# A change to a kernel

A Trainium2 kernel in Tile. Each change is traced through the code before it is run; then its result is given, and at the end why.

## The kernel

This version passes the check below.

~~~python
from collections import deque
from contextlib import ExitStack
import concourse.bass as bass
import concourse.tile as tile
from concourse import mybir
from concourse.bass import ts
from concourse._compat import with_exitstack
F32 = mybir.dt.float32
F32R = mybir.dt.float32r
U8 = mybir.dt.uint8
AF = mybir.ActivationFunctionType
ALU = mybir.AluOpType
PSUM = bass.MemoryType.PSUM
@with_exitstack
def lstm_ffn(ctx: ExitStack, tc: tile.TileContext, x, cond, wx_d, wh_d, b_d, k0_d, k1_d, k2_d, s0_d, s1_d, s2_d, out):
    nc = tc.nc
    P = 128
    N, T, D = x.shape
    H = cond.shape[1]
    G = 4 * H
    NQ = 4
    HQ = H // NQ
    F0 = k0_d.shape[1]
    F1 = k1_d.shape[1]
    FC0, FC1 = F0 // P, F1 // P
    NM = G // P
    SB = 16
    NB = T // SB
    TB = SB * N
    SH = 4
    PER_STEP = 12
    LAG = SB + 1
    WARM_UP = 9
    const = ctx.enter_context(tc.tile_pool(name="const", bufs=1))
    xpool = ctx.enter_context(tc.tile_pool(name="x", bufs=4))
    gpool = ctx.enter_context(tc.tile_pool(name="xg", bufs=NB))
    apool = ctx.enter_context(tc.tile_pool(name="act", bufs=24))
    hpool = ctx.enter_context(tc.tile_pool(name="hist", bufs=2))
    cell = ctx.enter_context(tc.tile_pool(name="cell", bufs=2))
    upool = ctx.enter_context(tc.tile_pool(name="bits", bufs=4))
    ps_g = ctx.enter_context(tc.tile_pool(name="ps_g", bufs=2, space=PSUM))
    ps_f = ctx.enter_context(tc.tile_pool(name="ps_f", bufs=4, space=PSUM))
    ps_o = ctx.enter_context(tc.tile_pool(name="ps_o", bufs=2, space=PSUM))
    ctx.enter_context(tc.manual_schedule())
    def act(shape, dtype, name):
        return apool.tile(shape, dtype, tag="act", name=name)
    xq = {}
    def load_x(i, half, engines):
        t = xq[i, half] = xpool.tile([P, SB // 2, HQ], F32, tag="x", name=f"x{i}_{half}")
        t0 = i * SB + half * (SB // 2)
        for q in range(NQ):
            engines[q % len(engines)].dma_start(
                out=t[q * N : (q + 1) * N], in_=x[:, t0 : t0 + SB // 2, ts(q, HQ)]
            )
    small = const.tile([P, 96], F32, name="small")
    b_raw, bias, warm = small[:, :32], small[:, 32:64], small[:, 64:66]
    nc.vector.memset(b_raw, 0.0)
    nc.vector.memset(warm, 0.0)
    wh = const.tile([P, 2, G], F32, name="wh")
    w0 = const.tile([P, 2, F0], F32R, name="w0")
    w1 = const.tile([P, FC0, F1], F32R, name="w1")
    w2 = const.tile([P, 2, FC1, P], F32R, name="w2")
    idle = const.tile([P, 512], mybir.dt.bfloat16, name="idle")
    nc.vector.memset(idle, 0.0)
    wx_rows = wx_d.rearrange("(q b j) g -> q j b g", q=NQ, b=2)
    wx_first = [act([P, 2, H], F32, f"wx_{g}") for g in range(2)]
    wx_rest = gpool.tile([P, 2, 2 * H], F32, tag="xg", name="wx_rest")
    wxf = wx_first + [wx_rest[:, :, ts(g, H)] for g in range(2)]
    def rows(t, q):
        return t[q * 32 : (q + 1) * 32]
    load_x(0, 0, [nc.sync, nc.scalar])
    for q in range(NQ):
        engine = (nc.sync, nc.scalar)[q % 2]
        engine.dma_start(out=rows(wx_first[0], q), in_=wx_rows[q, :, :, :H])
    load_x(0, 1, [nc.sync])
    for q in range(NQ):
        nc.scalar.dma_start(out=rows(wx_first[1], q), in_=wx_rows[q, :, :, ts(1, H)])
    nc.scalar.activation(warm[:, 1:], warm[:, :1], AF.Sigmoid)
    b_rows = b_d.rearrange("(g q b j) -> q g b j", g=4, q=NQ, b=2)
    for q in range(NQ):
        nc.sync.dma_start(out=b_raw[q * 32 : q * 32 + NM], in_=b_rows[q])
    for q in range(NQ):
        nc.sync.dma_start(out=rows(wx_rest, q), in_=wx_rows[q, :, :, 2 * H :])
    wh_rows = wh_d.rearrange("(q b j) g -> q j b g", q=NQ, b=2)
    for q in range(NQ):
        nc.sync.dma_start(out=rows(wh, q), in_=wh_rows[q])
    load_x(1, 0, [nc.sync])
    h_first = const.tile([P, HQ], F32, name="h_first")
    for q in range(NQ):
        nc.sync.dma_start(out=rows(h_first, q), in_=cond[:, ts(q, HQ)])
    load_x(1, 1, [nc.sync])
    scales = []
    for i, s_d in enumerate((s0_d, s1_d, s2_d)):
        s = const.tile([P, 1], F32, name=f"s{i}")
        nc.gpsimd.dma_start(out=s, in_=s_d.partition_broadcast(P))
        scales.append(s)
    k0_rows = k0_d.rearrange("(s q b j) g -> s q j b g", s=2, q=NQ, b=2)
    k0_bits = []
    for i in range(2):
        t = act([P, 2, F0], U8, f"k0_{i}")
        for q in range(NQ):
            nc.gpsimd.dma_start(out=rows(t, q), in_=k0_rows[i, q])
        k0_bits.append(t)
    sgn2, nsgn2, nsgn = [], [], []
    for i, s in enumerate(scales[:2]):
        g2 = const.tile([P, 1], F32, name=f"sgn2_{i}")
        nc.gpsimd.tensor_scalar(g2, s, 0.0, 4.0, ALU.is_ge, ALU.mult)
        nc.gpsimd.tensor_scalar(g2, g2, -2.0, 0.0, ALU.add, ALU.add)
        gn2 = const.tile([P, 1], F32, name=f"nsgn2_{i}")
        nc.gpsimd.tensor_scalar(gn2, g2, -1.0, 0.0, ALU.mult, ALU.add)
        gn = const.tile([P, 1], F32, name=f"nsgn_{i}")
        nc.gpsimd.tensor_scalar(gn, g2, -0.5, 0.0, ALU.mult, ALU.add)
        sgn2.append(g2)
        nsgn2.append(gn2)
        nsgn.append(gn)
    total = const.tile([P, 1], F32, name="total")
    nc.gpsimd.tensor_tensor(total, scales[0], sgn2[0], ALU.mult)
    nc.gpsimd.tensor_tensor(total, total, scales[1], ALU.mult)
    nc.gpsimd.tensor_tensor(total, total, sgn2[1], ALU.mult)
    nc.gpsimd.tensor_tensor(total, total, scales[2], ALU.mult)
    minus1 = const.tile([P, 1], F32, name="minus1")
    nc.gpsimd.memset(minus1, -1.0)
    k1_rows = k1_d.rearrange("(k p) f -> k p f", p=P)
    k2_rows = k2_d.rearrange("(k p) f -> p k f", p=P)
    bits = {}
    def load_bits(i):
        if i >= FC0 + 2:
            return
        t = bits[i] = upool.tile([P, 1024], U8, tag="bits", name=f"bits{i}")
        if i < FC0:
            nc.sync.dma_start(out=t, in_=k1_rows[i])
        else:
            nc.sync.dma_start(out=t.rearrange("p (k f) -> p k f", k=4), in_=k2_rows[:, ts(i - FC0, 4), :])
    def make_w0(k, half):
        cols = ts(half, F0 // 2)
        tmp = act([P, F0 // 2], F32, f"w0t{k}{half}")
        nc.scalar.activation(tmp, k0_bits[0][:, k, cols], AF.Identity, scale=sgn2[0])
        nc.vector.scalar_tensor_tensor(
            w0[:, k, cols], k0_bits[1][:, k, cols], nsgn2[0], tmp, ALU.mult, ALU.add
        )
    def make_w1(k):
        nc.scalar.activation(w1[:, k, :], bits[k], AF.Identity, bias=nsgn[1], scale=sgn2[1])
        load_bits(4 + k)
    def make_w2(k, m):
        nc.scalar.activation(
            w2[:, m, ts(k, 4)].rearrange("p k (q j) -> p k q j", q=NQ),
            bits[FC0 + k].rearrange("p (k q m j) -> p m k q j", k=4, q=NQ, m=2)[:, m],
            AF.Identity,
            bias=minus1,
            scale=2.0,
        )
    xT = {}
    def turn_x(i, half):
        full = act([P, SB // 2, 2, N], F32, f"xT{i}_{half}")
        nc.vector.transpose(
            full.rearrange("p t b n -> p (t b n)"), xq[i, half].rearrange("p t j -> p (t j)")
        )
        xT[i, half] = full
    wx = []
    def order_wx(g, copy):
        t = act([P, 2, 2, P], F32, f"wxo{g}")
        for k in range(2):
            copy(
                t[:, k].rearrange("p b (q j) -> p b q j", q=NQ),
                wxf[g][:, k, :].rearrange("p (q b j) -> p b q j", q=NQ, b=2),
            )
        wx.append(t)
    xg = {}
    def x_block(i):
        xg[i] = gpool.tile([P, SB, G // NQ], F32, tag="xg", name=f"xg{i}")
        side = 2 if i == 0 else 1
        for m0 in range(0, NM, side):
            ps = [ps_f.tile([P, 2, SB // 2, N], F32, tag="pf", name=f"px{i}_{m0 + j}") for j in range(side)]
            for half in range(2):
                for j in range(side):
                    g, b = divmod(m0 + j, 2)
                    for k in range(2):
                        nc.tensor.matmul(
                            ps[j][:, half],
                            wx[g][:, k, b, :],
                            xT[i, half][:, :, k, :],
                            start=(k == 0),
                            stop=(k == 1),
                            skip_group_check=True,
                        )
                        if k == 0:
                            yield 2
                    if half:
                        finish_x(i, m0 + j, ps[j])
                    yield 2
    def finish_x(i, m, p):
        out_t = xg[i]
        tmp = act([P, TB], F32, f"xb{i}_{m}")
        def turn(out_t=out_t, m=m, tmp=tmp):
            nc.vector.transpose(out_t[:, :, ts(m, 32)], tmp.rearrange("p (t n) -> p t n", n=N))
        def add_bias(m=m, p=p, tmp=tmp, turn=turn):
            nc.scalar.activation(
                tmp, p.rearrange("p h t n -> p (h t n)"), AF.Identity, bias=bias[:, m : m + 1]
            )
            on_vector(turn)
        on_scalar(add_bias)
    vector_queue, scalar_queue = deque(), deque()
    late = [False]
    def on_vector(f):
        vector_queue.append(f)
    def on_scalar(f):
        if late[0]:
            scalar_queue.append(f)
        else:
            f()
    def flush_vector(n=None):
        while vector_queue and n != 0:
            vector_queue.popleft()()
            n = None if n is None else n - 1
    wh_q = wh.rearrange("p k (g q j) -> p k q g j", g=4, q=NQ)
    hist, hparts = {}, {}
    def gates_from_h(t, hT):
        g = ps_g.tile([P, 4, HQ], F32, tag="gates", name=f"gates{t}")
        for k in range(2):
            for q in range(NQ):
                nc.tensor.matmul(
                    g[q * N : (q + 1) * N],
                    hT[:, k, :],
                    wh_q[:, k, q],
                    start=(k == 0),
                    stop=(k == 1),
                    skip_group_check=True,
                )
        return g
    def cell_step(t, g, c):
        a = cell.tile([P, 4, HQ], F32, tag="a", name=f"a{t}")
        nc.vector.tensor_tensor(
            a.rearrange("p g j -> p (g j)"), g.rearrange("p g j -> p (g j)"), xg[t // SB][:, t % SB, :], ALU.add
        )
        flush_vector()
        sig = cell.tile([P, 3, HQ], F32, tag="sig", name=f"sig{t}")
        nc.scalar.activation(sig, a[:, 0:3, :], AF.Sigmoid)
        cand = cell.tile([P, HQ], F32, tag="cand", name=f"cand{t}")
        nc.scalar.activation(cand, a[:, 3, :], AF.Tanh)
        while scalar_queue:
            scalar_queue.popleft()()
        kept = cell.tile([P, HQ], F32, tag="kept", name=f"kept{t}")
        nc.vector.tensor_mul(kept, sig[:, 1, :], c)
        new = cell.tile([P, HQ], F32, tag="new", name=f"new{t}")
        nc.vector.tensor_mul(new, sig[:, 0, :], cand)
        c = cell.tile([P, HQ], F32, tag="c", name=f"c{t}")
        nc.vector.tensor_add(c, kept, new)
        th = cell.tile([P, HQ], F32, tag="th", name=f"th{t}")
        nc.scalar.activation(th, c, AF.Tanh)
        h = cell.tile([P, HQ], F32, tag="h", name=f"h{t}")
        nc.vector.tensor_mul(h, sig[:, 2, :], th)
        i, s = divmod(t, SH)
        if s == 0:
            hist[i] = hpool.tile([P, 2, SH * N], F32, tag="hist", name=f"hist{i}")
        hT = hist[i][:, :, ts(s, N)]
        nc.vector.transpose(hT, h.rearrange("p (b j) -> p b j", b=2))
        return c, hT
    def split_h(i):
        b, s = divmod(i, SB // SH)
        if s == 0:
            hparts[b] = (
                hpool.tile([P, 2, TB], F32R, tag="hhi", name=f"hhi{b}"),
                hpool.tile([P, 2, TB], F32R, tag="hlo", name=f"hlo{b}"),
            )
        hi, lo = (p[:, :, ts(s, SH * N)] for p in hparts[b])
        full = hist.pop(i)
        nc.scalar.copy(hi, full)
        nc.vector.tensor_tensor(lo, full, hi, ALU.subtract)
    def evict(p, name):
        hi, lo = act([P, TB], F32R, f"{name}h"), act([P, TB], F32R, f"{name}l")
        nc.scalar.activation(hi, p, AF.Relu)
        on_vector(lambda: nc.vector.scalar_tensor_tensor(lo, p, 0.0, hi, ALU.max, ALU.subtract))
        return hi, lo
    def output(b, po):
        for half in range(2):
            o = act([P, SB // 2, 2, 32], F32, f"o{b}_{half}")
            for m in range(2):
                nc.vector.transpose(
                    o[:, :, m, :], po[m][:, ts(half, TB // 2)].rearrange("p (t n) -> p t n", n=N)
                )
                yield
            o = o.rearrange("p t m j -> p t (m j)")
            nc.vector.scalar_tensor_tensor(o, o, total, xq[b, half], ALU.mult, ALU.add)
            store(b, half, o, [nc.sync])
            yield
    def store(b, half, o, engines):
        t0 = b * SB + half * (SB // 2)
        for q in range(NQ):
            engines[q % len(engines)].dma_start(
                out=out[:, t0 : t0 + SB // 2, ts(q, HQ)], in_=o[q * N : (q + 1) * N]
            )
    def last_output(b, po, m, os):
        for half in range(2):
            if m == 0:
                os.append(act([P, SB // 2, 2, 32], F32, f"o{b}_{half}"))
            nc.vector.transpose(
                os[half][:, :, m, :], po[m][:, ts(half, TB // 2)].rearrange("p (t n) -> p t n", n=N)
            )
            o, res = os[half][:, :, m, :], xq[b, half][:, :, ts(m, 32)]
            if m == 0:
                nc.scalar.activation(o, o, AF.Identity, scale=total)
                nc.gpsimd.tensor_tensor(o, o, res, ALU.add)
            else:
                nc.vector.scalar_tensor_tensor(o, o, total, res, ALU.mult, ALU.add)
                store(b, half, os[half].rearrange("p t m j -> p t (m j)"), [nc.sync, nc.scalar, nc.gpsimd])
    def ffn_block(b):
        hi, lo = hparts.pop(b)
        a0 = []
        for m in range(FC0):
            p = ps_f.tile([P, TB], F32, tag="pf", name=f"p0_{b}_{m}")
            for n, (k, a) in enumerate(((0, hi), (0, lo), (1, hi), (1, lo))):
                nc.tensor.matmul(p, w0[:, k, ts(m, P)], a[:, k, :], start=(n == 0), stop=(n == 3))
                if n < 3:
                    yield 1
            a0.append(evict(p, f"a0_{b}_{m}"))
            yield 1
        flush_vector()
        for half in range(2):
            load_x(b, half, [nc.sync])
        po = [ps_o.tile([P, TB], F32, tag="po", name=f"po{b}_{m}") for m in range(2)]
        a1, os = {}, []
        def layer2(pairs):
            for m, k in pairs:
                for n in range(2):
                    nc.tensor.matmul(
                        po[m], w2[:, m, k], a1[k][n], start=(k == 0 and n == 0), stop=(k == FC1 - 1 and n == 1)
                    )
                    yield 1
                if k == FC1 - 1 and b == NB - 1:
                    last_output(b, po, m, os)
        p1 = {}
        order = [(m, k) for ks in (range(0, 6), range(6, FC0)) for m in (0, 1) for k in ks]
        order += [(m, k) for m in range(2, FC1) for k in range(FC0)]
        for m, k in order:
            if k == 0:
                p1[m] = ps_f.tile([P, TB], F32, tag="pf", name=f"p1_{b}_{m}")
            for n in range(2):
                nc.tensor.matmul(
                    p1[m],
                    w1[:, k, ts(m, P)],
                    a0[k][n],
                    start=(k == 0 and n == 0),
                    stop=(k == FC0 - 1 and n == 1),
                )
                if not (k == FC0 - 1 and n == 1):
                    yield 1
            if k == FC0 - 1:
                flush_vector()
                a1[m] = evict(p1.pop(m), f"a1_{b}_{m}")
                yield 1
                if m >= 2 and m < FC1 - 1:
                    yield from layer2([(0, m - 2), (1, m - 2)])
        last = FC1 - 1
        yield from layer2([(0, last - 2), (0, last - 1), (1, last - 2)])
        flush_vector()
        yield from layer2([(0, last), (1, last - 1), (1, last)])
        if b < NB - 1:
            outputs.append(output(b, po))
    outputs = deque()
    p_idle = ps_f.tile([P, TB], F32, tag="pf", name="p_idle")
    for n in range(WARM_UP):
        nc.tensor.matmul(p_idle, idle[:, :P], idle, start=True, stop=True)
    turn_x(0, 0)
    order_wx(0, nc.vector.tensor_copy)
    turn_x(0, 1)
    nc.vector.transpose(bias, b_raw)
    order_wx(1, nc.scalar.copy)
    for i in range(4):
        load_bits(i)
    hT = const.tile([P, 2, N], F32, name="hT_first")
    c = cell.tile([P, HQ], F32, tag="c", name="c_first")
    nc.vector.memset(c, 0.0)
    then = {
        1: lambda: order_wx(2, nc.scalar.copy),
        2: lambda: make_w0(0, 0),
        3: lambda: order_wx(3, nc.scalar.copy),
        4: lambda: make_w0(0, 1),
        5: lambda: turn_x(1, 0),
        6: lambda: nc.vector.transpose(hT, h_first.rearrange("p (b j) -> p b j", b=2)),
        7: lambda: turn_x(1, 1),
    }
    n = 0
    for _ in x_block(0):
        if vector_queue:
            flush_vector()
            n += 1
            if n in then:
                then[n]()
    def fill():
        for i in range(1, NB):
            yield from x_block(i)
        for b in range(NB):
            yield from ffn_block(b)
    chores = deque()
    chores += [lambda h=h: make_w0(1, h) for h in range(2)]
    chores += [lambda k=k: make_w1(k) for k in range(FC0)]
    chores += [lambda k=k, m=m: make_w2(k, m) for k in range(2) for m in range(2)]
    turns = {1: (2, 0), 3: (2, 1), 7: (3, 0), 9: (3, 1)}
    for i in (2, 3):
        for half in range(2):
            load_x(i, half, [nc.sync])
    work = fill()
    first = (NB - 1) * NM * 8
    done = 0
    for t in range(T):
        g = gates_from_h(t, hT)
        c, hT = cell_step(t, g, c)
        flush_vector()
        due = None
        if t in turns:
            turn_x(*turns[t])
        if chores and t % SH != SH - 1 and not LAG <= t < LAG + 3:
            due = chores.popleft()
        if outputs and next(outputs[0], "end") == "end":
            outputs.popleft()
        goal = (t + 1) * first // LAG if t < LAG else first + (t + 1 - LAG) * PER_STEP
        while done < goal:
            before = len(vector_queue)
            done += next(work)
            if due and len(vector_queue) > before:
                due()
                due, late[0] = None, True
            if len(vector_queue) > 1:
                flush_vector(1)
        late[0] = False
        if due:
            due()
        if t % SH == SH - 1:
            split_h(t // SH)
    for n, _ in enumerate(work):
        flush_vector()
        if outputs and n % 4 == 0 and next(outputs[0], "end") == "end":
            outputs.popleft()
_INS = [
    "x", "cond_1024", "L0_cond_Wx", "L0_cond_Wh", "L0_cond_b",
    "L0_ffn_k0", "L0_ffn_k1", "L0_ffn_k2", "L0_ffn_s0", "L0_ffn_s1", "L0_ffn_s2",
]
def kernel(**inputs):
    import numpy as _np
    import concourse.bacc as _bacc
    import concourse.tile as _tile
    from concourse import mybir as _mybir
    from concourse.bass_utils import run_bass_kernel_spmd as _run
    nc = _bacc.Bacc("TRN2", target_bir_lowering=False, num_devices=1)
    arrays, args = {}, []
    for name in _INS:
        a = _np.ascontiguousarray(inputs[name])
        arrays[f"in_{name}_dram"] = a
        args.append(nc.dram_tensor(f"in_{name}_dram", a.shape, _mybir.dt.from_np(a.dtype), kind="ExternalInput").ap())
    x = inputs["x"]
    args.append(nc.dram_tensor("out_dram", x.shape, _mybir.dt.float32, kind="ExternalOutput").ap())
    with _tile.TileContext(nc) as tc:
        lstm_ffn(tc, *args)
    r = _run(nc, [arrays], core_ids=[0])
    return r.results[0]["out_dram"]
~~~

## The check

Each version is built for the chip and then run in the instruction-level simulator with its race detector on. The run must end, and the outputs must be finite and agree with the reference within bounds. A version can fail by a data race, a semaphore race, a deadlock, NaN or inf, wrong values, a read of memory that it has not written, or a refusal by the build. The simulator fills memory that was never written with NaN and refuses most reads of bytes that still belong to an earlier tile. Tile gives a tile its slot at its first write; tiles of one tag take their slots in the order in which the code first writes them, while other ready work may be reordered; a deadlock over slots is found when the kernel is built. The race detector takes semaphore waits and drains, with what follows from them, as order. Queue order serves between TensorE's matmuls and transposes, except in the row-tile case below; on another engine it does not order a compute instruction's write after an earlier compute instruction's read, whatever the distance. It also counts as data races, when nothing orders them, two engines on one PSUM bank and 32-partition quadrant, reads included; two matmuls from different row tiles of one tiling mode into one bank and quadrant; and two Pool instructions in which different Q7 cores both read or both write the same 16 partitions, the cores being counted from each operand's start partition. A wait on an engine's compute instruction covers its earlier compute instructions. Most reads of SBUF or PSUM bytes last written under another tensor's name are refused, padding included.

## Change 1, to the kernel above

~~~diff
--- before.py
+++ after.py
@@ -30,7 +30,7 @@
     SH = 4
     PER_STEP = 12
     LAG = SB + 1
-    WARM_UP = 9
+    WARM_UP = 8
     const = ctx.enter_context(tc.tile_pool(name="const", bufs=1))
     xpool = ctx.enter_context(tc.tile_pool(name="x", bufs=4))
     gpool = ctx.enter_context(tc.tile_pool(name="xg", bufs=NB))
@@ -53,13 +53,14 @@
                 out=t[q * N : (q + 1) * N], in_=x[:, t0 : t0 + SB // 2, ts(q, HQ)]
             )
     small = const.tile([P, 96], F32, name="small")
-    b_raw, bias, warm = small[:, :32], small[:, 32:64], small[:, 64:66]
+    b_raw, bias = small[:, :32], small[:, 32:64]
     nc.vector.memset(b_raw, 0.0)
-    nc.vector.memset(warm, 0.0)
     wh = const.tile([P, 2, G], F32, name="wh")
     w0 = const.tile([P, 2, F0], F32R, name="w0")
     w1 = const.tile([P, FC0, F1], F32R, name="w1")
     w2 = const.tile([P, 2, FC1, P], F32R, name="w2")
+    warm = const.tile([P, 40], F32, name="warm")
+    nc.vector.memset(warm, 0.0)
     idle = const.tile([P, 512], mybir.dt.bfloat16, name="idle")
     nc.vector.memset(idle, 0.0)
     wx_rows = wx_d.rearrange("(q b j) g -> q j b g", q=NQ, b=2)
@@ -72,34 +73,33 @@
     for q in range(NQ):
         engine = (nc.sync, nc.scalar)[q % 2]
         engine.dma_start(out=rows(wx_first[0], q), in_=wx_rows[q, :, :, :H])
-    load_x(0, 1, [nc.sync])
-    for q in range(NQ):
-        nc.scalar.dma_start(out=rows(wx_first[1], q), in_=wx_rows[q, :, :, ts(1, H)])
-    nc.scalar.activation(warm[:, 1:], warm[:, :1], AF.Sigmoid)
+    load_x(0, 1, [nc.sync, nc.scalar])
+    nc.scalar.activation(warm[:, 1:2], warm[:, :1], AF.Sigmoid)
     b_rows = b_d.rearrange("(g q b j) -> q g b j", g=4, q=NQ, b=2)
     for q in range(NQ):
-        nc.sync.dma_start(out=b_raw[q * 32 : q * 32 + NM], in_=b_rows[q])
+        nc.gpsimd.dma_start(out=b_raw[q * 32 : q * 32 + NM], in_=b_rows[q])
+    for q in range(NQ):
+        nc.sync.dma_start(out=rows(wx_first[1], q), in_=wx_rows[q, :, :, ts(1, H)])
     for q in range(NQ):
         nc.sync.dma_start(out=rows(wx_rest, q), in_=wx_rows[q, :, :, 2 * H :])
     wh_rows = wh_d.rearrange("(q b j) g -> q j b g", q=NQ, b=2)
     for q in range(NQ):
         nc.sync.dma_start(out=rows(wh, q), in_=wh_rows[q])
-    load_x(1, 0, [nc.sync])
     h_first = const.tile([P, HQ], F32, name="h_first")
-    for q in range(NQ):
-        nc.sync.dma_start(out=rows(h_first, q), in_=cond[:, ts(q, HQ)])
-    load_x(1, 1, [nc.sync])
+    nc.gpsimd.dma_start(out=h_first, in_=cond.rearrange("n (q j) -> q n j", q=NQ))
     scales = []
     for i, s_d in enumerate((s0_d, s1_d, s2_d)):
         s = const.tile([P, 1], F32, name=f"s{i}")
         nc.gpsimd.dma_start(out=s, in_=s_d.partition_broadcast(P))
         scales.append(s)
+    load_x(1, 0, [nc.sync])
+    load_x(1, 1, [nc.sync])
     k0_rows = k0_d.rearrange("(s q b j) g -> s q j b g", s=2, q=NQ, b=2)
     k0_bits = []
     for i in range(2):
         t = act([P, 2, F0], U8, f"k0_{i}")
         for q in range(NQ):
-            nc.gpsimd.dma_start(out=rows(t, q), in_=k0_rows[i, q])
+            nc.sync.dma_start(out=rows(t, q), in_=k0_rows[i, q])
         k0_bits.append(t)
     sgn2, nsgn2, nsgn = [], [], []
     for i, s in enumerate(scales[:2]):
@@ -302,7 +302,7 @@
                 nc.gpsimd.tensor_tensor(o, o, res, ALU.add)
             else:
                 nc.vector.scalar_tensor_tensor(o, o, total, res, ALU.mult, ALU.add)
-                store(b, half, os[half].rearrange("p t m j -> p t (m j)"), [nc.sync, nc.scalar, nc.gpsimd])
+                store(b, half, os[half].rearrange("p t m j -> p t (m j)"), [nc.sync, nc.scalar])
     def ffn_block(b):
         hi, lo = hparts.pop(b)
         a0 = []
@@ -372,9 +372,7 @@
     nc.vector.memset(c, 0.0)
     then = {
         1: lambda: order_wx(2, nc.scalar.copy),
-        2: lambda: make_w0(0, 0),
         3: lambda: order_wx(3, nc.scalar.copy),
-        4: lambda: make_w0(0, 1),
         5: lambda: turn_x(1, 0),
         6: lambda: nc.vector.transpose(hT, h_first.rearrange("p (b j) -> p b j", b=2)),
         7: lambda: turn_x(1, 1),
@@ -392,7 +390,7 @@
         for b in range(NB):
             yield from ffn_block(b)
     chores = deque()
-    chores += [lambda h=h: make_w0(1, h) for h in range(2)]
+    chores += [lambda k=k, h=h: make_w0(k, h) for k in range(2) for h in range(2)]
     chores += [lambda k=k: make_w1(k) for k in range(FC0)]
     chores += [lambda k=k, m=m: make_w2(k, m) for k in range(2) for m in range(2)]
     turns = {1: (2, 0), 3: (2, 1), 7: (3, 0), 9: (3, 1)}
~~~

### Trace

1. The hunks, in order.
   - `WARM_UP` goes from 9 to 8: one fewer matmul into `p_idle`, tag `pf`.
   - `warm` becomes its own const tile [P, 40] F32. `small` keeps `b_raw` and `bias`.
   - `load_x(0, 1)` is issued from sync and scalar. The sigmoid writes `warm[:, 1:2]`. `b_raw` loads move to gpsimd, `wx_first[1]` to sync.
   - `h_first` is loaded by one gpsimd DMA from a rearranged `cond`.
   - `load_x(1, ·)` moves after the scales. The k0 loads move to sync.
   - The final `store` loses gpsimd.
   - `then` loses entries 2 and 4. All four `make_w0` calls head `chores`, so every later chore slips.

2. Sizes. `rows` covers 32 partitions, so N = 32, H = 256, HQ = 64 and G = 1024. The 1024-wide `bits` tiles agree with F1 = 1024 and a k2 width of 256. `range(6, FC0)` and the act tile size agree with F0 = 1024, FC0 = FC1 = 8. `turns` reaches block 3, so NB = 4, T = 64, TB = 512.

3. Warm-up matmuls. `p_idle` is written by TensorE and read by nobody. Eight or nine writes of `start=True, stop=True` differ only in time, and its bank is handed on in TensorE order to a `px` tile.

4. Is every byte of `warm` that is read written first? `nc.vector.memset(warm, 0.0)` covers all 40 columns. The activation reads column 0 and writes column 1, under the same name. Columns 64 to 95 of `small` are now touched by nobody. Closed.

5. Does SBUF still hold it? In bytes per partition:
   - const: wh 8192, w0 8192, w1 32768, w2 8192, idle 1024, small 384, h_first 256, hT_first 256, eleven [P,1] tiles at 32 bytes 352, sum 59616.
   - x 8192, xg 65536, act 24 × 2048 = 49152.
   - hist 2048, hhi and hlo 16384.
   - cell 2 × (1024 + 768 + 6 × 256) = 6656.
   - bits 4096.

   The old total is 211680, and 160 more gives 211840. The Trainium skill's SBUF page gives 224 KiB less 16 KiB of descriptor scratch, 212992 bytes. That leaves about 1,000, so it fits, narrowly.

6. Startup loads. `b_raw` is memset by VectorE and then partly overwritten by gpsimd DMAs on partitions 32q to 32q+7. The write-after-write is on the same tile, so Tile emits a wait, and the four DMAs touch disjoint partitions. `nc.vector.transpose(bias, b_raw)` reads the same tile and waits for all of them. The `wx_first[1]` rows and the x0 rows have the same destinations as before. Only the issuing queue differs, and plain copies are legal from sync, scalar and gpsimd alike.

7. Is the single `h_first` DMA legal and rightly ordered? The destination is [128, 64] and the source is [4, 32, 64] with steps 64, 256, 1. Both hold 8192 elements. Differing ranks already occur in the `b_raw` load: [8, 32] is fed from a [4, 2, 32] source. Flat destination row p = 32q + n takes `cond[n, 64q + j]`, for example p = 33 takes n = 1, columns 64 to 127. The former four DMAs gave exactly that. The SBUF side has its partition in dim 0, and the source's extra dim lies in DRAM, so the partition-step trap does not arise. The values agree.

8. Can the sync queue block itself? Its order is x0 halves, wx_0, wx_1, wx_rest, wh, x1, k0, bits 0 to 3, then x2 and x3. k0 takes fresh act slots and bits 0 to 3 take fresh slots. x2 waits for `turn_x(0, ·)` and x3 for `turn_x(1, ·)`. Both transposes are emitted before `load_x(2, …)` and depend only on earlier sync loads. No cycle.

9. `then` without 2 and 4. `n` still counts each flush. `order_wx(2)` runs at n = 1 (m = 0) and `order_wx(3)` at n = 3 (m = 2), before m = 4 and m = 6 read `wx[2]` and `wx[3]`. The turns of x1 and of `hT` come at 5, 6 and 7, and eight finishes reach 7. Closed.

10. Do the longer-lived k0 tiles exhaust act? `make_w0` now runs at t = 0, 1, 2 and 4, because t = 3 has t % 4 = 3. Under strict rotation of 24 slots a late tile would meet a live k0. The passing code already writes more than 24 act tiles while `wxo0` to `wxo3` live until block 3 ends, so strict rotation cannot be the rule. Slots come from the free ones. Live at t = 4: four wxo, two k0, two xT1, two xT2, plus transient `xb1_m` and w0t tiles, well under 24. k0 is gone long before the FFN's sixteen a0 tiles. No deadlock follows.

11. Is w0 written before the FFN reads it? `first` = 3 × 8 × 8 = 192, and the goal reaches 192 at t = 16. `ffn_block(0)` starts at t = 17, while the last w0 chore is at t = 4. Closed.

12. And w1? Chore steps are 0, 1, 2, 4, 5, 6, 8, 9, 10, 12, 13, 14, 16, 20, 21, 22. The four w0 chores take the first four, and w1 k = 0 to 7 take 5 through 14. w1 is first read after 32 FFN units, at t = 19. `load_bits(4 + k)` still follows the reader of the tile it replaces, and bits 8 and 9 come from k = 4 and 5, at t = 9 and 10. Closed.

13. And w2, which slips furthest? Its four chores fall at t = 16, 20, 21 and 22. The first `layer2` follows layer 0 (32 units) and three m of layer 1 (48 units), so it starts after unit 80. At t = 22 the goal is 192 + 6 × 12, that is 72 FFN units. At t = 23 it is 84, so the read is emitted there. `make_w2(1, 1)` is emitted by the end of t = 22 at the latest, through `if due: due()`. All of w2 precedes its first reader by one step.

14. `make_w0` inside the recurrence. The ACT read of U8 with `scale=sgn2[0]` and the VectorE combine keep the same operands and engines. `tmp` is a fresh act tile, and both edges are tracked by Tile.

15. Final store. `engines[q % 2]` covers q = 0 to 3, so all four row groups are stored once, after VectorE's last write of `o`.

16. Weighing. No unordered access, missing writer or slot cycle appeared. The riskiest new access is the read of w2 by `layer2` at t = 23, closed by `make_w2(1, 1)` running at t = 22. Next is the space margin of about 1,000 bytes. The forecast is a pass.

Verdict before the run: it passes the check (chance of passing: 90 in 100).

### Result

The version passed the check. It also gave the right result on a Trainium2 chip.

## Why change 1 passed

A near version read memory that it had not written, or went out of bounds:

~~~text
RuntimeError: Attempt to read data for sbuf tensor w0_91 (id: 8) accessed memory that's uninitialized
~~~

From that version to this one:

~~~diff
--- before.py
+++ after.py
@@ -54,11 +54,12 @@
             )
     small = const.tile([P, 96], F32, name="small")
-    b_raw, bias, warm = small[:, :32], small[:, 32:64], small[:, 64:66]
+    b_raw, bias = small[:, :32], small[:, 32:64]
     nc.vector.memset(b_raw, 0.0)
-    nc.vector.memset(warm, 0.0)
     wh = const.tile([P, 2, G], F32, name="wh")
     w0 = const.tile([P, 2, F0], F32R, name="w0")
     w1 = const.tile([P, FC0, F1], F32R, name="w1")
     w2 = const.tile([P, 2, FC1, P], F32R, name="w2")
+    warm = const.tile([P, 40], F32, name="warm")
+    nc.vector.memset(warm, 0.0)
     idle = const.tile([P, 512], mybir.dt.bfloat16, name="idle")
     nc.vector.memset(idle, 0.0)
@@ -74,5 +75,5 @@
         engine.dma_start(out=rows(wx_first[0], q), in_=wx_rows[q, :, :, :H])
     load_x(0, 1, [nc.sync, nc.scalar])
-    nc.scalar.activation(warm[:, 1:], warm[:, :1], AF.Sigmoid)
+    nc.scalar.activation(warm[:, 1:2], warm[:, :1], AF.Sigmoid)
     b_rows = b_d.rearrange("(g q b j) -> q g b j", g=4, q=NQ, b=2)
     for q in range(NQ):
@@ -390,5 +391,5 @@
             yield from ffn_block(b)
     chores = deque()
-    chores += [lambda h=h: make_w0(k, h) for k in range(2) for h in range(2)]
+    chores += [lambda k=k, h=h: make_w0(k, h) for k in range(2) for h in range(2)]
     chores += [lambda k=k: make_w1(k) for k in range(FC0)]
     chores += [lambda k=k, m=m: make_w2(k, m) for k in range(2) for m in range(2)]
~~~

The risk sits where `make_w0` joins `chores` from two loops. The line is `lambda k=k, h=h: make_w0(k, h) for k in range(2) for h in range(2)`. Its defaults fix each pair when the lambda is made, so the four chores write `w0[:, 0, cols]` and `w0[:, 1, cols]` in both halves, at t = 0, 1, 2 and 4. `ffn_block(0)` first reads `w0[:, 0, ...]` at t = 17.

The near version had `lambda h=h: make_w0(k, h)`. There `k` stays a free name of the comprehension, and every call comes after the loop left it at 1. Both halves of `w0[:, 1]` were written twice and `w0[:, 0]` never, since this change also dropped entries 2 and 4 of `then`, the old writers of k = 0. The message names `w0_91` as uninitialized, which fits; that the read was the first layer-0 matmul is likely, as the message names no instruction.

The deciding rules are Python's late binding, visible in the code, and the checker's refusal of unwritten memory. In the kernel before the change the same `h=h` form was safe, because it passed the constant: `make_w0(1, h)`.

The trace in hindsight. The forecast was right. Step 11 came nearest to the deciding place: it closed the w0 read by time (t = 4 before t = 17) but never tested which slices the lambdas write, nor the `k=k` default. Step 12 is false in "at t = 9 and 10": the w1 chores k = 4 and 5 run at t = 10 and 12. Step 8 is false in "depend only on earlier sync loads": `load_x(0, 0, [nc.sync, nc.scalar])` and the second x0 half also use the scalar queue; no cycle follows either way. Its order "x0 halves, wx_0" is also false, because `load_x(0, 1, ...)` is issued after the `wx_first[0]` loads; this too makes no cycle. Step 2 inferred F0, F1 and NB, as no input shapes are printed. The pass settles the space margin, the act slots and the rearranged `cond` load.

To carry over. When calls written out with constants move into lambdas made by a nested comprehension, check that every loop name is bound as a default, and list which slices of the target tile the calls then write before its first reader.
